# A change to a kernel

A Trainium2 kernel in raw Bass. Each change is traced through the code before it is run; then its result is given, and at the end why.

## The inputs

The reference program's inputs, by name, type and shape:

~~~text
x: float32 [16, 224, 512]
ctx_1024: float32 [16, 750, 512]
L0_attn_wq: float32 [512, 512]
L0_attn_aq: float32 [16, 512]
L0_attn_bq: float32 [512, 16]
L0_attn_wk: float32 [512, 512]
L0_attn_ak: float32 [16, 512]
L0_attn_bk: float32 [512, 16]
L0_attn_wv: float32 [512, 512]
L0_attn_av: float32 [16, 512]
L0_attn_bv: float32 [512, 16]
L0_attn_wo: float32 [512, 512]
L0_attn_ao: float32 [16, 512]
L0_attn_bo: float32 [512, 16]
L0_xattn_sa_wq: float32 [512, 512]
L0_xattn_sa_bq: float32 [512]
L0_xattn_sa_wk: float32 [512, 512]
L0_xattn_sa_bk: float32 [512]
L0_xattn_sa_wv: float32 [512, 512]
L0_xattn_sa_bv: float32 [512]
L0_xattn_ln1_g: float32 [512]
L0_xattn_ln1_b: float32 [512]
L0_xattn_ca_wq: float32 [512, 512]
L0_xattn_ca_bq: float32 [512]
L0_xattn_ca_wk: float32 [512, 512]
L0_xattn_ca_bk: float32 [512]
L0_xattn_ca_wv: float32 [512, 512]
L0_xattn_ca_bv: float32 [512]
L0_xattn_ln2_g: float32 [512]
L0_xattn_ln2_b: float32 [512]
L0_xattn_fc1_w: float32 [512, 2048]
L0_xattn_fc1_b: float32 [2048]
L0_xattn_fc2_w: float32 [2048, 512]
L0_xattn_fc2_b: float32 [512]
L0_xattn_ln3_g: float32 [512]
L0_xattn_ln3_b: float32 [512]
L0_ffn_w1: float32 [2048, 512]
L0_ffn_b1: float32 [2048]
L0_ffn_w2: float32 [512, 2048]
L0_ffn_b2: float32 [512]
~~~

## The kernel

This version passes the check below. Parts that the changes do not touch are left out, as marked.

~~~python
from contextlib import ExitStack
import math
import concourse.bass as bass
from concourse import mybir
ALU = mybir.AluOpType
ACT = mybir.ActivationFunctionType
AX = mybir.AxisListType
F32 = mybir.dt.float32
F16 = mybir.dt.float16
BF16 = mybir.dt.bfloat16
P = 128
D = 512
DC = D // P
T = 224
HD = 32
GH = P // HD
G = D // P
TILES = (0, T - P)
S_X, S_WEIGHT = 4.0, 16.0
S_STACK = S_X * S_WEIGHT
S_ACT = 16.0
# ... lines 22 to 24 left out
S_QK = S_STACK * S_STACK
ROOT = math.sqrt(HD)
EXP_SCALE = 1.0 / (S_QK * ROOT)
# ... lines 28 to 31 left out
VW = 2 * HD + 1
ST_RING = 3
FF = 2048
KC_CROSS = 125
KT_PAD = 752
# ... lines 37 to 81 left out
def wait(eng, sem, value):
    if not isinstance(value, int) or value > 0:
        eng.wait_ge(sem, value)
def wait_apart(eng, sem, value, passed):
    wait(eng, sem, value)
# ... lines 87 to 91 left out
class WeightSplit:
    RING, PS_RING = 4, 3
    def __init__(self, sem, pieces, loras, stage, ab, ps):
        self.pieces, self.loras, self.stage, self.ab, self.ps = pieces, loras, stage, ab, ps
# ... lines 96 to 98 left out
    def bank(self, n):
        return self.ps[:, 2 * (n % self.PS_RING):2 * (n % self.PS_RING) + 2, :]
    def sync(self, sp):
        for n, (src, _, _) in enumerate(self.pieces):
# ... lines 103 to 105 left out
    def tensor(self, pe):
        pe.wait_ge(self.ab_loaded, 32 * len(self.loras))
        for n in range(len(self.pieces)):
            if n >= self.PS_RING:
                pe.wait_ge(self.merged, n - self.PS_RING + 1)
            for c in range(2):
                at = (n % 2 * 2 + c) * P
                last = pe.matmul(self.bank(n)[:, c, :], self.ab[:, n // 2, 0, at:at + P], self.ab[:, n // 2, 1, :],
                                 start=True, stop=True)
            last.then_inc(self.lora_full, 1)
    def scalar_start(self, act):
        for n, lora in enumerate(self.loras):
            for k in range(2):
                act.dma_start(self.ab[:, n, k, :], lora[k]).then_inc(self.ab_loaded, 16)
    def scalar(self, act):
        for n, (_, hi, _) in enumerate(self.pieces):
            act.wait_ge(self.merged, n + 1)
            act.mul(hi, self.stage[:, n % self.RING], S_WEIGHT).then_inc(self.w_hi_done, 1)
    def vector(self, dve):
        def low(n):
# ... lines 126 to 129 left out
        for n in range(len(self.pieces)):
# ... lines 131 to 133 left out
            dve.scalar_tensor_tensor(stage, self.bank(n), 1.0 / 16, stage, ALU.mult, ALU.add).then_inc(self.merged, 1)
            if n:
                low(n - 1)
        low(len(self.pieces) - 1)
class Preparation:
    def __init__(self, sem, small, pieces, memory, sums):
# ... lines 140 to 149 left out
        for k, (kind, *_) in enumerate(pieces):
# ... lines 151 to 199 left out
    def vector(self, dve, m):
# ... lines 201 to 203 left out
        if self.pieces[k][0] == "sum":
            column = self.pieces[k][2]
            dve.wait_ge(self.loaded[k % 2], self.loads[k % 2][k // 2] + 16)
            dve.tensor_reduce(self.sums[:, column:column + 1], self.rows[:, k % 2, :], AX.X, ALU.add,
                              apply_absolute_value=True).then_inc(self.summed, 1)
        elif self.pieces[k][0] == "mean" and self.pieces[k][1] == 3:
            dve.wait_ge(self.sums_in, 16)
            sums = self.rows.rearrange("p s n -> p (s n)").rearrange("p (k w i) -> p w k i", w=2, i=8)
            dve.tensor_reduce(self.inverse, sums, AX.XY, ALU.add).then_inc(self.mean_step, 1)
# ... lines 213 to 217 left out
    def gpsimd(self, pool, m):
# ... lines 219 to 224 left out
        wait(pool, self.stored[place], self.stores[place][k // 2])
# ... lines 226 to 241 left out
class Memory:
    def __init__(self, nc, st):
        def sb(name, shape, dt=F32):
            return st.enter_context(nc.sbuf_tensor(f"at_{name}", shape, dt))
        self.sb = sb
        first, second = self.first, self.second = sb("w_first", [P, 8192]), sb("w_second", [P, 6144])
        early, prep, masks = sb("early", [P, 4096]), sb("prep", [P, 4096]), sb("masks", [P, 4 * KT_PAD])
        stacks, values = self.stacks_flat, self.values_flat = sb("stacks", [P, 6 * 1792], F16), sb("values", [P, 6 * 520], F16)
        self.early, self.prep, self.masks = early, prep, masks
        def halves(space, cols):
            return [space[:, n * cols * 2:(n + 1) * cols * 2].bitcast(F16).rearrange("p (c n) -> p c n", c=DC)
                    for n in range(2)]
        self.weights = [halves(first, 2048), halves(second, 1536), halves(first, 1536)]
        self.stage = early[:, :].rearrange("p (r c n) -> p r c n", r=4, c=2)
        self.ab = prep[0:16, :].rearrange("p (n k m) -> p n k m", n=4, k=2)
        self.c_rows = early[:, 0:3072].rearrange("p (c d) -> p c d", d=D)
        self.x_parts = early[0:T // 2, 3072:4096].bitcast(F16).rearrange("p (t i d) -> p t i d", i=2, t=2)
        self.c_parts = prep[:, 0:3072].bitcast(F16).rearrange("p (c i d) -> p c i d", i=2, d=D)
        small = masks[:, :].bitcast(F16)
        self.ot = small[:, 0:1792].rearrange("p (i c t) -> p i c t", i=2, c=DC)
        self.mask_eye = small[:, 1792:1920]
        self.mask_q = small[:, 1920:2144]
        self.mask_k = small[0:T // 2, 2368:2816].rearrange("p (c k) -> p c k", c=2)
        self.ct = [space.bitcast(F16).rearrange("p (i c k) -> p i c k", i=2, c=DC)
                   for space in (masks[:, 0:4 * KT_PAD], second[:, 0:4 * KT_PAD])]
        self.x_rows, self.x_res = sb("x_rows", [P, 2, 2, D]), sb("x_res", [P, 2, 2, D])
        self.xt_flat, self.proj_flat = sb("xt", [P, 1792]), sb("proj", [P, 2048])
        self.xt = self.xt_flat[:, :].bitcast(F16).rearrange("p (b i c t) -> p b i c t", b=2, i=2, c=DC)
        self.proj = self.proj_flat[:, 0:1948].bitcast(F16).rearrange("p (g n) -> p g n", g=2)
        def stack(flat, keys):
            return flat[0:97].rearrange("p (h n) -> p h n", h=GH, n=T + keys)
        def value(flat, chunk, chunks):
            return flat[0:chunk].rearrange("p (c h v) -> p c h v", c=chunks, h=GH)
        self.stacks = [stack(stacks[:, s * 1792:(s + 1) * 1792], T) for s in range(6)]
        self.values = [value(values[:, s * 520:(s + 1) * 520], T // 2, 2) for s in range(6)]
        self.cross_stacks = [stack(flat, 6 * KC_CROSS) for flat in (
            first[:, 6144:8092].bitcast(F16), second[:, 3008:4956].bitcast(F16),
            stacks[:, 3896:7792], stacks[:, 0:3896])]
        self.cross_values = [value(flat, KC_CROSS, 6) for flat in (
# ... lines 281 to 286 stand in the diff
        self.o_sum = sb("o_sum", [P, 2, GH, HD])
        self.rden = sb("rden", [P, 2, 2, GH])
        self.o = self.o_flat[:, :].rearrange("p (b t d) -> p b t d", b=2, t=2)
        self.yn_flat = sb("yn", [P, 2 * D])
        self.z, self.yn, self.y = sb("z", [P, 2, D]), self.yn_flat[:, :].rearrange("p (t d) -> p t d", t=2), sb("y", [P, 2, D])
        self.mx = [sb("mx", [P, 6, 2, GH]), sb("mx_cross", [P, 4, 2, GH])]
        self.mrow = sb("mrow", [GH, 2, T], F16)
        self.stats, self.mv = sb("stats", [P, 2, 6]), sb("mv", [P, 2, 2])
        self.ve, self.rstd = sb("ve", [P, 2]), sb("rstd", [P, 2])
        self.neghalf = sb("neghalf", [P, 2])
        self.ident = sb("ident", [P, P])
        self.v_bias, self.gain, self.shift = sb("v_bias", [P, D]), sb("gain", [P, D]), sb("shift", [P, D])
        self.b2_row = sb("b2_row", [P, D])
# ... lines 300 to 305 stand in the diff
        self.number, self.jobs = {}, []
        self.full_index, self.hi_index, self.free_index = {}, {}, {}
    def take_bank(self, layer, job):
        self.number[job] = len(self.jobs)
        self.jobs.append((layer, job))
    def add(self, layer, job, moved_out, split):
        self.take_bank(layer, job)
        self.full_index[job] = len(self.full_index)
        if moved_out:
            self.free_index[job] = len(self.free_index)
        if split:
            self.hi_index[job] = len(self.hi_index)
    def bank(self, *job):
        return self.number[job] % 2
    def bank_released(self, *job):
        if self.number[job] < 2:
            return None
        layer, last = self.jobs[self.number[job] - 2]
        return layer.released(*last)
class Signals:
    def __init__(self, sem):
        self.x_rows_in = [sem("x_rows_in0"), sem("x_rows_in1")]
        self.x_res_in = [sem("x_res_in0"), sem("x_res_in1")]
        self.proj_full, self.proj_hi, self.proj_free = sem("proj_full"), sem("proj_hi"), sem("proj_free")
        self.spilled = [sem("spilled0"), sem("spilled1")]
        self.stacked = [sem("stacked0"), sem("stacked1")]
        self.mrow_in = [sem("mrow_in0"), sem("mrow_in1")]
        self.qk_full, self.max_done = sem("qk_full"), sem("max_done")
        self.st_full, self.exp_done, self.lo_done, self.pv_done = (
            sem("st_full"), sem("exp_done"), sem("lo_done"), sem("pv_done"))
        self.pv_evac, self.rden_done, self.osum_done, self.o_done = (
            sem("pv_evac"), sem("rden_done"), sem("osum_done"), sem("o_done"))
        self.stats_done, self.mv_done = sem("stats_done"), sem("mv_done")
        self.ve_done, self.rstd_done = sem("ve_done"), sem("rstd_done")
        self.yn_done, self.stored = sem("yn_done"), sem("stored")
        self.w_in, self.z_done, self.res_done = sem("w_in"), sem("z_done"), sem("res_done")
        self.yg_done, self.y_done = sem("yg_done"), sem("y_done")
        self.v_bias_in, self.gain_in = sem("v_bias_in"), sem("gain_in")
# ... lines 344 to 349 left out
class Attention:
    STACK_DMAS = 4
    def __init__(self, nc, signals, index, tag, mem, jobs, x_in, kv_in, x_out, w, biases, norm, before):
        self.index, self.tag, self.mem, self.jobs, self.before = index, tag, mem, jobs, before
        self.x_in, self.kv_in, self.x_out, self.w, self.biases, self.norm = x_in, kv_in, x_out, w, biases, norm
        self.NB = x_in.shape[0]
        self.b0, self.b_end = index * self.NB, (index + 1) * self.NB
        self.cross, self.causal = kv_in is not None, before is None
        self.has_wo = self.causal
        self.KT = kv_in.shape[1] if self.cross else T
        self.NCH = 6 if self.cross else 2
        self.KC = self.KT // self.NCH
# ... lines 362 to 364 left out
        self.P_COLS = T + P if self.causal else 2 * T
# ... lines 366 to 368 left out
        self.stacks, self.values = (mem.cross_stacks, mem.cross_values) if self.cross else (mem.stacks, mem.values)
        self.RING = len(self.stacks)
        self.tile0, self.pair0 = (0, 0) if before is None else (before.tile_end, before.pair_end)
        self.tile_end = self.tile0 + G * self.NB * self.QTILES
        self.pair_end = self.pair0 + G * self.NB * self.PAIRS
        sb = mem.sb
        self.mx, self.mrow = mem.mx[1 if self.cross else 0], mem.mrow
        self.stats, self.mv, self.ve, self.rstd = mem.stats, mem.mv, mem.ve, mem.rstd
        self.spill = nc.dram_tensor(f"{tag}_spill", [2, P, 2 * T + 2 * self.KT], F16).ap()
        s = signals
        if biases is not None:
            self.b_cols, self.b_cols_done = sb(f"{tag}_b_cols", [P, 2, G]), s.b_cols_done
# ... lines 381 to 383 left out
        self.qk_full, self.max_done = s.qk_full, s.max_done
        self.st_full, self.exp_done, self.lo_done, self.pv_done = s.st_full, s.exp_done, s.lo_done, s.pv_done
# ... lines 386 to 399 left out
        else:
            self.UNIT_JOBS, self.LAST_K, self.LAST_V = ["qk", "v0"], "qk", "v0"
            self.HALVED = ["qk", "v0", "y0", "y1"]
            self.IN_JOBS = ["x0", "x1"]
        self.OUT_JOBS = ["ot0", "ot1", "y0", "y1"] if self.has_wo else []
        self.UNSPLIT_JOBS = ["y0", "y1"] if self.cross else ["y0", "y1", "row"]
        self.ALL_JOBS = ([] if self.cross else self.IN_JOBS) + self.OUT_JOBS + self.UNIT_JOBS + ["row"]
        self.full_index, self.hi_index, self.free_index = jobs.full_index, jobs.hi_index, jobs.free_index
    def index_job(self, kind, b, g, n):
        if kind in self.ALL_JOBS and n != "first half":
            self.jobs.add(self, (kind, b, g), not self.by_scalar(kind), kind not in self.UNSPLIT_JOBS)
    def halves_of(self, kind, b, g):
        if kind in self.HALVED:
            yield self, kind, b, g, "first half"
        yield self, kind, b, g, 0
    def inputs(self, b):
        return [(self, kind, self.b0 + b, 0, 0) for kind in self.IN_JOBS]
    def unit(self, u):
        b, g = self.b0 + u // G, u % G
        for kind in self.UNIT_JOBS:
            yield from self.halves_of(kind, b, g)
            if kind == self.LAST_K:
                yield self, "spill", b, g, 0
        yield self, "stack", b, g, 0
    def maxima(self, u):
        return [(self, "max", self.b0 + u // G, u % G, n) for n in range(self.QTILES)]
    def no(self, b, g, per_unit, n):
        return (G * b + g) * per_unit + n
    def tile(self, b, g, n):
        return self.tile0 + (G * (b - self.b0) + g) * self.QTILES + n
    def pair(self, b, g, n):
        return self.pair0 + (G * (b - self.b0) + g) * self.PAIRS + n
    def place(self, b, g):
        return (G * b + g) % self.RING
    def back(self, b, batches):
        return self if b - batches >= self.b0 else self.before
    def qs(self, b, g):
        return self.stacks[self.place(b, g)][:, :, 0:T]
    def ks(self, b, g):
# ... lines 439 to 446 stand in the diff
        if self.by_scalar(kind):
            return self.proj_hi, self.hi_index[kind, b, g] + 1
        return self.proj_free, self.free_index[kind, b, g] + 1
    def inputs_in(self, b, kind):
        if not self.cross:
            return [self.released("x1", b, 0)]
        turn = (b - self.b0) // 2 + 1
        return [(self.xt_in[b % 2], 32 * turn) if kind == "q" else (self.ct_in[b % 2], 96 * turn)]
    def projected(self, b):
        return max(self.full_index[kind, b, G - 1] + 1 for kind in self.UNIT_JOBS)
    def first_stacked(self, b, g):
        return min((self.full_index[kind, b, g], kind) for kind in self.UNIT_JOBS if kind[0] in "qk")[1]
    def first_projected(self, b, g):
        return min((self.full_index[kind, b, g], kind) for kind in self.UNIT_JOBS)[1]
    def last_projected(self):
        return max(self.full_index[kind, self.b_end - 1, G - 1] + 1 for kind in self.UNIT_JOBS)
    def all_projected(self, b, g):
        return max(self.free_index[kind, b, g] + 1 for kind in self.UNIT_JOBS if kind[0] in "qk")
    def stack_count(self, b, g, own):
        return 16 * self.STACK_DMAS * ((G * b + g) // 2 + own)
    def destination(self, kind, b, g, part):
        mem, KC, NCH, KT = self.mem, self.KC, self.NCH, self.KT
        if kind in ("x0", "x1"):
            k = int(kind[1])
            return mem.xt[:, b % 2, part, 2 * k:2 * k + 2, :], P, 2 * T, dict(c=2)
        if kind in ("ot0", "ot1"):
            k = int(kind[2])
            return mem.ot[:, part, 2 * k:2 * k + 2, :], P, 2 * T, dict(c=2)
        proj = mem.proj[:, g % 2, 0:2 * T + 2 * KT]
        q_at, k_at = ((T + KT, T), (0, 2 * T + KT))[part]
        if kind == "qk":
            quarters = proj.rearrange("p (w n) -> p w n", n=T)
            return quarters[:, 2:0:-1, :] if part == 0 else quarters[:, 0:4:3, :], P, 2 * T, dict(c=2)
        if kind == "q":
            return proj[:, q_at:q_at + T], P, T, None
        if kind[0] == "k":
            n = KT // 2
# ... lines 484 to 486 left out
        cols = slice(0, HD) if part == 0 else slice(HD + 1, VW)
        return self.vs(b, g)[:, c0:c1, :, cols], KC, (c1 - c0) * P, dict(c=c1 - c0, h=GH)
    def source(self, kind, b, g, bank):
        _, parts, n, dims = self.destination(kind, b, g, 0)
        ps = self.mem.ps_proj[0:parts, bank, 0:n]
        if dims is None:
            return ps
        if "h" in dims:
            return ps.rearrange("p (c h t) -> p c h t", **dims)
        return ps.rearrange("p (c t) -> p c t", **dims)
    def job_scale(self, kind):
        return S_X if kind[0] in "xo" else 1.0
    def parts_of(self, kind, b, g, bank):
        hi, lo, ps = self.destination(kind, b, g, 0)[0], self.destination(kind, b, g, 1)[0], self.source(kind, b, g, bank)
        if self.biases is None or kind[0] not in "qk":
            return [(hi, lo, ps, None)]
        if kind == "qk":
            return [(hi[:, i, :], lo[:, i, :], ps[:, i, :], self.b_cols[:, i, g:g + 1]) for i in range(2)]
        which = 0 if kind == "q" else 1
        return [(hi, lo, ps, self.b_cols[:, which, g:g + 1])]
    def o_view(self, g, c0, c1):
        return self.mem.o_raw[:, g % 2, :, :].rearrange("p t (h v) -> p t h v", h=GH)[:, :, :, c0:c1]
    def sync(self, sp, kind, b, g, n):
        mem, before = self.mem, self.before
        if kind == "load":
# ... lines 512 to 517 left out
            for t, q0 in enumerate(TILES):
# ... lines 519 to 521 left out
        elif kind == "load c":
            if b == self.b0:
                sp.wait_ge(self.rows_clear, 1)
            wait(sp, self.c_split, 3 * (b - self.b0 - 1) + n + 1 if b > self.b0 else 0)
# ... lines 526 to 529 left out
            else:
                for c in (4, 5):
                    n_rows = min(P, self.KT - c * P)
                    sp.dma_start(mem.c_rows[0:n_rows, c, :], rows[c * P:c * P + n_rows, :]).then_inc(self.c_rows_in[n], 16)
        elif self.cross and kind in ("x0", "x1"):
# ... lines 535 to 541 left out
        elif self.cross and kind in self.IN_JOBS:
# ... lines 543 to 552 left out
        elif kind == "residual":
# ... lines 554 to 559 left out
            for t, q0 in enumerate(TILES):
                sp.dma_start(mem.x_res[:, b % 2, t, :], self.x_in[b - self.b0, q0:q0 + P, :]).then_inc(self.x_res_in[b % 2], 16)
        elif kind == "spill":
            sp.wait_ge(self.proj_free, self.all_projected(b, g))
            wait(sp, self.stacked[g % 2], self.stack_count(b, g, 0))
            sp.dma_start(self.spill[g % 2], mem.proj[:, g % 2, 0:2 * T + 2 * self.KT]).then_inc(self.spilled[g % 2], 16)
        elif kind == "stack":
            sp.wait_ge(self.spilled[g % 2], 16 * ((G * b + g) // 2 + 1))
            width = T + self.KT
            heads, to = self.spill[g % 2].rearrange("(h d) n -> d h n", d=HD), self.stacks[self.place(b, g)]
# ... lines 570 to 574 left out
        elif kind == "row":
            sp.wait_ge(*self.released(kind, b, g))
            sp.dma_start(self.qs(b, g)[96:97], self.mrow[:, g % 2, :]).then_inc(self.mrow_in[g % 2], 16)
# ... lines 578 to 596 left out
    def transposes(self, pe, bank, n, tiles):
        for rows, chunks, at in tiles:
            for c in range(chunks):
                k = rows.shape[0]
                last = pe.transpose(self.mem.ps_proj[:, bank, c * n + at:c * n + at + k],
                                    rows[:, c * P:(c + 1) * P], self.mem.ident[0:k, 0:k])
        return last
    def split_product(self, pe, out, left, right, halves=(0, 1)):
        for c in range(DC):
            if c // (DC // 2) in halves:
                for n, (i, j) in enumerate(((0, 0), (0, 1), (1, 0))):
# ... lines 608 to 610 left out
    def project(self, pe, kind, b, g, bank, n, halves):
        mem, w, KC, KT = self.mem, self.w_part, self.KC, self.KT
        xt = mem.xt[:, b % 2]
        kvt = mem.ct[b % 2] if self.cross else xt
        if kind[0] == "v":
# ... lines 616 to 618 left out
            if kind in self.HALVED:
                wanted = wanted[:len(wanted) // 2] if n == "first half" else wanted[len(wanted) // 2:]
            for c_ in wanted:
                out = mem.ps_proj[0:KC, bank, (c_ - c0) * P:(c_ - c0 + 1) * P]
                last = self.split_product(pe, out, lambda i, c: kvt[:, i, c, c_ * KC:(c_ + 1) * KC],
                                          lambda j, c: w[j][:, c, col:col + P])
            return last
        wanted = {"q": [(0, xt, 0, T, 0)], "k0": [(D, kvt, 0, KT // 2, 0)], "k1": [(D, kvt, KT // 2, KT // 2, 0)],
                  "qk": [(0, xt, 0, T, 0), (D, xt, 0, T, T)]}[kind]
        parts = halves
        if kind == "qk":
            wanted, parts = [wanted[i] for i in halves], (0, 1)
        for w0, rows, t0, nt, at in wanted:
            col = w0 + g * P
            out = mem.ps_proj[:, bank, at:at + nt]
# ... lines 634 to 636 left out
    def tensor(self, pe, kind, b, g, n):
        mem, QTILES, HALF = self.mem, self.QTILES, self.HALF
        KC, KT, NCH = self.KC, self.KT, self.NCH
        if kind in self.ALL_JOBS:
            bank = self.jobs.bank(kind, b, g)
            halves = (0, 1) if kind not in self.HALVED else (0,) if n == "first half" else (1,)
            if 0 in halves:
                bank_released = self.jobs.bank_released(kind, b, g)
                if bank_released is not None:
                    pe.wait_ge(*bank_released)
            if kind in ("x0", "x1"):
                if kind == "x0":
                    pe.wait_ge(self.x_rows_in[b % 2], 32 * (b // 2 + 1))
                c0 = 2 * int(kind[1]) * P
                last = self.transposes(pe, bank, T, [(mem.x_rows[:, b % 2, t, c0:c0 + 2 * P], 2, q0)
                                                     for t, q0 in enumerate(TILES)])
            elif kind in ("ot0", "ot1"):
                pe.wait_ge(self.o_done, self.no(b, G - 1, 1, 1))
                c0 = 2 * int(kind[2]) * P
                last = self.transposes(pe, bank, T, [(mem.o[:, b % 2, t, c0:c0 + 2 * P], 2, q0)
                                                     for t, q0 in enumerate(TILES)])
            elif kind == "row":
                pe.wait_ge(self.max_done, self.tile(b, g, QTILES))
                rows = self.MAX_ROWS
                for t, q0 in enumerate(self.MAX_TILES[0:2]):
                    last = pe.transpose(mem.ps_proj[0:GH, bank, q0:q0 + rows], self.mx[0:rows, self.place(b, g), t, :],
                                        mem.ident[0:rows, 0:rows])
            elif kind in ("y0", "y1"):
                if b == self.b0:
                    pe.wait_ge(self.first_weights.w_lo_done, 8)
                pe.wait_ge(self.proj_free, self.free_index["ot1", b, 0] + 1)
                q0 = TILES[int(kind[1])]
                last = self.split_product(pe, mem.ps_proj[:, bank, :], lambda i, c: mem.ot[:, i, c, q0:q0 + P],
                                          lambda j, c: self.w_part[j][:, c, 3 * D:4 * D], halves=halves)
            else:
                if b == self.b0 and g == 0 and 0 in halves and kind == self.first_projected(b, g):
                    if self.causal:
                        pe.wait_ge(self.first_weights.w_lo_done, 6)
                    else:
                        pe.wait_ge(self.w_in, 32 * self.index)
                for inputs in self.inputs_in(b, kind):
                    pe.wait_ge(*inputs)
                last = self.project(pe, kind, b, g, bank, n, halves)
            if 1 in halves:
                last.then_inc(self.proj_full, 1)
        elif kind == "max":
# ... lines 683 to 694 stand in the diff
                rows, keys = self.MAX_ROWS, (T // 2 if self.causal else T, T)
                out = mem.ps_qk[0:rows, n % 2, 0:2 * T].rearrange("p (t k) -> p t k", t=2)
                if self.causal and b == self.b0 and g == 0 and n < 2:
                    pe.matmul(out[:, 0, T // 2:T], mem.mask_eye[:, 0:rows], mem.mask_q[:, T // 2:T], start=True, stop=True)
                for t, q0 in enumerate(self.MAX_TILES[0:2]):
                    last = pe.matmul(out[:, t, 0:keys[t]], qs[0:96, n, q0:q0 + rows], ks[0:96, n, 0:keys[t]],
                                     start=True, stop=not self.causal)
                    if self.causal:
                        last = pe.matmul(out[:, t, q0:q0 + rows], mem.mask_eye[:, 0:rows], mem.mask_q[:, 0:rows],
                                         start=False, stop=True)
            last.then_inc(self.qk_full, 1)
        elif kind == "scores":
            qs, ks = self.qs(b, g), self.ks(b, g)
            if n == 0:
# ... lines 709 to 720 stand in the diff
                last = pe.matmul(late[:, P - KC:P], ks[:, h, KC:T], qs[:, h, KC:T], start=False, stop=True)
# ... lines 722 to 728 stand in the diff
            vs = self.vs(b, g)
            if n % HALF == 0:
                wait(pe, self.pv_evac, self.no(b, g, 2, n // HALF))
            if n == 0:
                pe.wait_ge(self.proj_free, self.free_index[self.LAST_V, b, g] + 1)
            pe.wait_ge(self.lo_done, self.pair(b, g, n + 1))
            h, c0 = n // (NCH // 2), 2 * (n % (NCH // 2))
            for c in (c0, c0 + 1):
                for t, q0 in enumerate(TILES):
                    at = (c - c0) * T + q0
                    if self.causal and c == 1:
                        if t == 0:
                            continue
                        at = T
                    both = [(mem.p_hi[0:KC, n % 4, at:at + P], VW), (mem.p_lo[0:KC, n % 4, at:at + P], HD + 1)]
                    for k, (left, cols) in enumerate(both if c == 0 else both[::-1]):
                        at_h = h % 2 * VW
                        last = pe.matmul(mem.ps_pv[:, t, at_h:at_h + cols], left, vs[:, c, h, 0:cols],
                                         start=n % HALF == 0 and c == 0 and t == 0 and k == 0,
                                         stop=n % HALF == HALF - 1 and c == NCH - 1 and t == 1 and k == 1)
            last.then_inc(self.pv_done, 1)
    def scalar(self, act, kind, b, g, n):
        mem, HALF = self.mem, self.HALF
        if n == "first half":
            return
        if kind in self.ALL_JOBS and self.by_scalar(kind):
            act.wait_ge(self.proj_full, self.full_index[kind, b, g] + 1)
            wait(act, self.mrow_in[g % 2], 16 * ((G * b + g) // 2))
            act.activation(self.mrow[:, g % 2, :], mem.ps_proj[0:GH, self.jobs.bank(kind, b, g), 0:T], ACT.Copy, bias=LIFT,
                           scale=-1.0 / S_QK).then_inc(self.proj_hi, 1)
        elif kind in self.ALL_JOBS and kind not in self.UNSPLIT_JOBS:
            if kind[0] in "qk" and kind == self.first_stacked(b, g):
                wait(act, self.spilled[g % 2], 16 * ((G * b + g) // 2))
            act.wait_ge(self.proj_full, self.full_index[kind, b, g] + 1)
            for hi, _, ps, bias in self.parts_of(kind, b, g, self.jobs.bank(kind, b, g)):
                if bias is None:
                    last = act.mul(hi, ps, self.job_scale(kind))
                else:
                    if b == self.b0 and g == 0:
                        act.wait_ge(self.b_cols_done, self.index)
                    last = act.activation(hi, ps, ACT.Identity, bias=bias)
            last.then_inc(self.proj_hi, 1)
        elif kind == "scores":
# ... lines 772 to 780 stand in the diff
                wait(act, self.osum_done, self.no(b, g, 1, -1))
                wait(act, self.rden_done, self.no(b, g, 1, -1))
            act.copy(mem.o_raw[:, g % 2, :, 2 * VW * n:2 * VW * (n + 1)], mem.ps_pv).then_inc(self.pv_evac, 1)
    def vector(self, dve, kind, b, g, n):
        mem, before = self.mem, self.before
        if n == "first half":
            return
        if kind in self.ALL_JOBS and not self.by_scalar(kind):
            bank = self.jobs.bank(kind, b, g)
            if kind[0] == "y":
                t = int(kind[1])
                dve.wait_ge(self.proj_full, self.full_index[kind, b, g] + 1)
                if t == 0:
                    wait(dve, self.yn_done, 2 * b)
                    dve.wait_ge(self.x_res_in[b % 2], 32 * (b // 2 + 1))
                dve.scalar_tensor_tensor(mem.z[:, t, :], mem.ps_proj[:, bank, :], 1.0 / S_STACK, mem.x_res[:, b % 2, t, :],
                                         ALU.mult, ALU.add).then_inc(self.proj_free, 1)
            elif kind == "row":
                dve.wait_ge(self.proj_full, self.full_index[kind, b, g] + 1)
                wait(dve, self.mrow_in[g % 2], 16 * ((G * b + g) // 2))
                dve.tensor_scalar(self.mrow[:, g % 2, :], mem.ps_proj[0:GH, bank, 0:T], -1.0 / S_QK, LIFT,
                                  ALU.mult, ALU.add).then_inc(self.proj_free, 1)
            else:
                dve.wait_ge(self.proj_hi, self.hi_index[kind, b, g] + 1)
                for hi, lo, ps, bias in self.parts_of(kind, b, g, bank):
                    if bias is None:
                        last = dve.scalar_tensor_tensor(lo, ps, self.job_scale(kind), hi, ALU.mult, ALU.subtract)
                    else:
                        last = dve.scalar_tensor_tensor(lo, ps, bias, hi, ALU.add, ALU.subtract)
                last.then_inc(self.proj_free, 1)
        elif kind == "max":
            dve.wait_ge(self.qk_full, self.tile(b, g, n + 1))
# ... lines 813 to 819 stand in the diff
                dve.tensor_reduce(self.mx[0:rows, at, :, n], mem.ps_qk[0:rows, n % 2, 0:2 * T].rearrange("p (t k) -> p t k", t=2),
                                  AX.X, ALU.max).then_inc(self.max_done, 1)
# ... lines 822 to 828 stand in the diff
            wait(dve, self.o_done, self.no(b, g, 1, -1))
            dve.reciprocal(mem.rden[:, g % 2, :, :].unsqueeze(3), self.o_view(g, HD, HD + 1)).then_inc(self.rden_done, 1)
        elif kind == "norm":
            if self.has_wo:
                dve.wait_ge(self.proj_free, self.free_index["y1", b, 0] + 1)
            else:
                dve.wait_ge(self.z_done, b - self.NB + 1)
            for t in range(2):
                dve.bn_stats(self.stats[:, t, :], mem.z[:, t, :]).then_inc(self.stats_done, 1)
            wait(dve, self.yn_done, 2 * b)
            dve.wait_ge(self.stats_done, 2 * b + 2)
            for t in range(2):
                dve.bn_aggr(self.mv[:, t, :], self.stats[:, t, :]).then_inc(self.mv_done, 1)
        elif kind == "set slot":
            if g >= 2:
                dve.wait_ge(self.pv_done, before.pair_end)
            elif g == 1 or n == 1:
                dve.wait_ge(self.proj_full, before.last_projected())
            if n == 0:
                dve.memset(self.ks(b, g)[96:97], S_QK).then_inc(self.slots_set, 1)
            else:
                dve.memset(self.vs(b, g)[:, :, :, HD:HD + 1], S_STACK).then_inc(self.slots_set, 1)
        elif kind == "clear rows":
            dve.memset(mem.c_rows[96:P, 5, :], 0.0).then_inc(self.rows_clear, 1)
        elif kind == "apply":
            dve.wait_ge(self.rstd_done, b + 1)
            if self.norm is None:
                wait(dve, self.stored, 32 * b)
            else:
                wait(dve, self.y_done, b - self.NB)
            for t in range(2):
                dve.tensor_scalar((mem.y if self.norm is None else mem.yn)[:, t, :], mem.z[:, t, :], self.mv[:, t, 0:1],
                                  self.rstd[:, t:t + 1], ALU.subtract, ALU.mult).then_inc(self.yn_done, 1)
    def gpsimd(self, pool, kind, b, g, n):
        mem, at = self.mem, b - self.b0
        if kind == "split x":
            pool.wait_ge(self.x_rows_in[b % 2], 32 * (b // 2 + 1))
            if at >= 1:
# ... lines 867 to 886 left out
        elif kind == "evacuate" and n == 1:
            u = G * b + g
            pool.wait_ge(self.pv_evac, self.no(b, g, 2, 2))
            wait(pool, self.o_done, u)
# ... lines 891 to 910 left out
            if g == G - 1 and not self.has_wo:
                pool.wait_ge(self.o_done, u + 1)
                pool.wait_ge(self.res_done, b - self.NB + 1)
                wait(pool, self.yn_done, 2 * b)
# ... lines 915 to 921 left out
        elif kind == "apply" and self.norm is not None:
# ... lines 923 to 925 left out
            wait(pool, self.stored, 32 * b)
# ... lines 927 to 931 left out
class FeedForward:
    ROWS = 2 * P
    FC, FB = FF // P, FF // 512
    def __init__(self, sem, mem, jobs, cross, x_in, x_skip, x_out, fc1, fc2, bit1, bit2, bit_biases, norm, b1_cols, b2_in,
                 w_mean):
        self.mem, self.jobs, self.cross = mem, jobs, cross
# ... lines 938 to 940 left out
        self.last = self.NB - 1
# ... lines 942 to 963 left out
        self.counts, self.at, self.g_index = dict.fromkeys(self.STEPS, 0), {}, {}
    def views(self, mem):
# ... lines 966 to 968 left out
        self.f1 = [[mem.early[:, 1024 * q:1024 * q + 1024].bitcast(F16).rearrange("p (c n) -> p c n", c=DC)
# ... lines 970 to 989 left out
        at = 0
# ... lines 991 to 1003 left out
    def step(self, b):
        def of(kind, at, tiles=(0, 1), n=0):
            return self, kind, at, tiles, n
        now, late, later, soon = 0 <= b < self.NB, 0 <= b - 1 < self.NB, 0 <= b - 2 < self.NB, b + 1 < self.NB
        if 0 < b and soon:
            yield of("load", b + 1)
        for n in range(self.FC // 2):
# ... lines 1011 to 1017 left out
            if late and n < len(chain) and chain[n] is not None:
# ... lines 1019 to 1021 left out
            elif late and n == self.FC // 2 - 1:
# ... lines 1023 to 1026 left out
        for n in range(2 * self.FB + 1):
            if late and n < 2 * self.FB:
# ... lines 1029 to 1031 left out
            if late and n > 0:
# ... lines 1033 to 1040 left out
        if late:
# ... lines 1042 to 1102 left out
    def sync(self, sp, kind, b, tiles, n):
        cross = self.cross
# ... lines 1105 to 1112 left out
        elif kind == "f2 in":
            sp.wait_ge(cross.proj_full, cross.last_projected())
            sp.wait_ge(cross.pv_done, cross.pair(cross.b_end - 1, 2, 0))
# ... lines 1116 to 1150 left out
        elif kind == "hq in":
            for t in tiles:
                sp.wait_ge(self.h_dve, self.done("h_dve", "h_round", b, t))
                wait(sp, self.d_full, 2 * (b - 1) + t + 1 if b > 0 else 0)
# ... lines 1155 to 1159 left out
    def tensor(self, pe, kind, b, tiles, n):
        mem, ROWS, FB, FC = self.mem, self.ROWS, self.FB, self.FC
        if kind in self.F_JOBS:
            j, bank = self.F_JOBS.index(kind), self.jobs.bank(kind, b, 0)
            ps = mem.ps_proj[:, bank, :]
            if n == 0:
                pe.wait_ge(*self.jobs.bank_released(kind, b, 0))
            if j < 2:
                if j == 0:
                    pe.wait_ge(self.x_rows_in[b % 2], 32 * (b // 2 + 1))
                for t in range(2):
                    for c in range(2):
                        last = pe.transpose(ps[:, c * ROWS + t * P:c * ROWS + (t + 1) * P],
                                            self.x_rows[:, b % 2, t, (2 * j + c) * P:(2 * j + c + 1) * P], mem.ident[:, :])
            else:
# ... lines 1175 to 1180 left out
                out = ps[:, f * ROWS:(f + 1) * ROWS]
                for c in range(n % 2 * 2, n % 2 * 2 + 2):
                    for k, (w, x) in enumerate(((0, 0), (0, 1), (1, 0))):
# ... lines 1184 to 1187 left out
        elif kind in self.C0_PARTS or kind == "c1":
# ... lines 1189 to 1194 left out
            if t == 0 and chunks[0] == 0:
                if b == 0:
                    pe.wait_ge(self.cross.max_done, self.cross.tile_end)
# ... lines 1198 to 1200 left out
            for c in chunks:
                for k, (x, w) in enumerate(((0, 0), (0, 1), (1, 0))):
# ... lines 1203 to 1206 left out
        elif kind in self.G_JOBS:
            index, bank = self.g_index[kind, b, tiles[0]], self.g_bank(kind, b, tiles[0])
            if index == 0:
                pe.wait_ge(self.cross.lo_done, self.cross.pair_end)
            wait(pe, self.g_free, index - 1)
# ... lines 1212 to 1215 left out
            for c in range(DC):
                last = pe.matmul(mem.ps_g[:, bank, :], self.xqt[:, c, t * P:(t + 1) * P],
                                 self.w1[:, c, 512 * f:512 * (f + 1)], start=c == 0, stop=c == DC - 1)
            last.then_inc(self.g_full, 1)
        elif kind in ("d0", "d1"):
# ... lines 1221 to 1225 left out
            wait(pe, self.z2_done, 2 * b + t - 1)
# ... lines 1227 to 1230 left out
    def scalar(self, act, kind, b, tiles, n):
        mem, ROWS, FB = self.mem, self.ROWS, self.FB
        if kind[0] == "f" and kind[1] != "x" and n < 3:
            return
        if kind in self.F_JOBS:
            j, number = self.F_JOBS.index(kind), self.f_number(kind, b)
            src = mem.ps_proj[:, self.jobs.bank(kind, b, 0), :]
            act.wait_ge(self.f_full, number + 1)
            wait(act, self.f_lo, number - 1)
            if j < 2:
                act.activation(self.full[:, j % 2, :], src, ACT.Copy, scale=S_ACT)
                act.activation(self.xt[:, 0, 2 * j:2 * j + 2, :], src.rearrange("p (c t) -> p c t", c=2), ACT.Copy,
                               scale=S_ACT).then_inc(self.f_free, 1)
            else:
                for f in range(2):
                    cols, chunk = slice(f * ROWS, (f + 1) * ROWS), 2 * (j - 2) + f
                    bias = self.b1_cols[:, chunk:chunk + 1]
                    act.activation(self.full[:, j % 2, cols], src[:, cols], ACT.Relu, bias=bias, scale=RESPLIT)
                    last = act.activation(self.ht[:, 0, chunk, :], src[:, cols], ACT.Relu, bias=bias, scale=RESPLIT)
                last.then_inc(self.f_free, 1)
        elif kind == "x5":
            act.wait_ge(self.x_dve, self.done("x_dve", "apply5", b, tiles[0]))
            for t in tiles:
                wait(act, self.xqt_in[t], 16 * b)
# ... lines 1255 to 1257 left out
        elif kind[0:4] == "gelu":
# ... lines 1259 to 1263 left out
            wait(act, self.hqt_in[t], 16 * b if k % FB == 0 else 0)
# ... lines 1265 to 1281 left out
    def scales(self, dve, which, chain, first, pool_chain, pool_count, columns, tiles):
        at = slice(tiles[0], tiles[-1] + 1)
        ms, rms, peak, clipped, inverse, to_int, to_real = (a[:, which, at] for a in (
            self.ms, self.rms, self.peak, self.clipped, self.inverse, self.to_int, self.to_real))
        self.link(dve, dve.tensor_reduce(ms, self.square_sum[:, which, at, 0:columns], AX.X, ALU.add), chain, first + 1)
# ... lines 1287 to 1293 left out
    def vector(self, dve, kind, b, tiles, n):
        mem, FB, z = self.mem, self.FB, self.z
# ... lines 1296 to 1324 left out
        elif kind == "apply5":
            dve.wait_ge(self.x_pool, self.done("x_pool", "norm5", b, tiles[0]))
            if b < self.last:
                wait(dve, self.z2_done, 2 * b)
            self.link(dve, self.normalize(dve, self.x5(b), z, 1, tiles), self.x_dve, self.done("x_dve", kind, b, tiles[0]))
        elif kind == "x5":
            at = slice(tiles[0], tiles[-1] + 1)
            self.link(dve, dve.tensor_reduce(self.peak[:, 0, at], self.x5(b)[:, at, :], AX.X, ALU.max,
# ... lines 1333 to 1343 left out
        elif kind in self.G_JOBS:
            k, t = int(kind[1]), tiles[0]
            cols = slice(512 * (k % FB), 512 * (k % FB + 1))
# ... lines 1347 to 1349 left out
            dve.scalar_tensor_tensor(self.hg[t][:, cols], mem.ps_g[:, self.g_bank(kind, b, t), :], self.to_real[:, 0, t:t + 1],
                                     self.bb1[:, cols], ALU.mult, ALU.add).then_inc(self.g_free, 1)
        elif kind[0:4] == "gelu":
            k, t = int(kind[4]), tiles[0]
            dve.wait_ge(self.gelu_done, 2 * FB * b + k + 1)
            dve.tensor_reduce(self.top[:, t, k % FB:k % FB + 1], self.hg[t][:, 512 * (k % FB):512 * (k % FB + 1)], AX.X,
                              ALU.max, apply_absolute_value=True).then_inc(self.h_dve, 1)
        elif kind == "h_scale":
# ... lines 1358 to 1360 left out
            self.link(dve, dve.tensor_reduce(self.peak[:, 1, at], self.top[:, at, :], AX.X, ALU.max), self.h_dve, first + 1)
# ... lines 1362 to 1380 left out
        elif kind == "apply6":
            dve.wait_ge(self.y_pool, self.done("y_pool", "last", b, tiles[0]))
            wait(dve, self.stored, 32 * b)
            self.normalize(dve, self.y, self.z2, 2, tiles).then_inc(self.y_dve, 1)
    def root(self, pool, which, chain, first, tiles):
        at = slice(tiles[0], tiles[-1] + 1)
# ... lines 1387 to 1391 left out
        mem, at, t0 = self.mem, slice(tiles[0], tiles[-1] + 1) if tiles else None, tiles[0] if tiles else None
# ... lines 1393 to 1432 left out
def pipeline(nc, sems, x, ctx, x1, x2, x3, out, attn, loras, sa_parts, sa_bias, ln1, ca_parts, ca_bias, ln2, f1_parts, fc1_b,
             f2_parts, fc2_b, ln3, w1, bit1_b, w2, bit2_b, prep, sums):
    st = ExitStack()
    def sem(name):
        return sems.enter_context(nc.semaphore(f"at_{name}"))
    with st:
        mem, jobs, signals = Memory(nc, st), Jobs(), Signals(sem)
        causal = Attention(nc, signals, 0, "causal", mem, jobs, x, None, x1, attn, None, None, None)
        own = Attention(nc, signals, 1, "self", mem, jobs, x1, None, x2, sa_parts, sa_bias, ln1, causal)
        cross = Attention(nc, signals, 2, "cross", mem, jobs, x2, ctx, x3, ca_parts, ca_bias, ln2, own)
        layers, NB = [causal, own, cross], x.shape[0]
        pieces = []
        for n, d in enumerate(attn):
# ... lines 1446 to 1449 left out
        preparation = Preparation(sem, lambda name, shape: mem.sb(name, shape)[:, :], prep, mem.prep, sums)
        masks_clear, const_pool, const_dve = sem("masks_clear"), sem("const_pool"), sem("const_dve")
        b_cols_in, b_cols_done, b2_in = signals.b_cols_in, signals.b_cols_done, sem("b2_in")
        b1_cols = mem.sb("b1_cols", [P, FF // P])
# ... lines 1454 to 1459 left out
        def step(layer, b, g):
# ... lines 1461 to 1467 left out
            for token in table.order[g]:
                kind, n = token.rstrip("0123456789"), token[len(token.rstrip("0123456789")):]
                part, n = 0, int(n or 0)
                if token[:-1] in table.HALVED:
                    token, part = token[:-1], "first half" if token[-1] == "a" else 0
                if kind == "S":
                    at, what = resolve(b, g + (0 if n >= layer.AHEAD else 1)), ("scores", n)
# ... lines 1475 to 1484 left out
                elif token in layer.IN_JOBS:
                    late = layer.cross and g == 0
                    at, what = None if late and b == layer.b0 else resolve(b + (1 if late else 2)), (token, part)
# ... lines 1488 to 1510 left out
        def start():
# ... lines 1512 to 1528 left out
            for n in range(causal.AHEAD):
                yield causal, "scores", 0, 0, n
        def spread(work, among):
            for n, event in enumerate(among):
                yield from work[n * len(work) // len(among):(n + 1) * len(work) // len(among)]
                yield event
        def change():
# ... lines 1536 to 1550 left out
            early = cross.inputs(0) + list(cross.unit(0)) + list(cross.unit(1))
            yield from spread(early, rest)
# ... lines 1553 to 1565 left out
            for n in range(cross.AHEAD):
                yield cross, "scores", b0, 0, n
        def turnover():
# ... lines 1569 to 1575 left out
            at = [n for n, event in enumerate(events) if event[1] == "c0 part 0"][0]
            first, rest = [of("fx0", 0, 0, 1), of("fx1", 0, 0, 1)] + events[:at], events[at:]
            steps = [list(step(cross, last, g)) for g in (1, 2, 3)]
            rows = [n for n, event in enumerate(steps[1]) if event[1] == "row"][0]
# ... lines 1580 to 1609 left out
        last = cross.b_end - 1
# ... lines 1611 to 1623 left out
        block = st.enter_context(nc.Block())
# ... lines 1625 to 1669 left out
        def _(dve):
            for slot in mem.stacks:
                dve.memset(slot[96:97, :, T:], S_QK)
            for n, slot in enumerate(mem.values):
# ... lines 1674 to 1711 left out
def decoder_layer(nc, x, ctx, attn, loras, sa, sa_bias, ln1, ca, ca_bias, ln2, fc1, fc1_b, fc2, fc2_b, ln3,
# ... lines 1713 to 1718 left out
    sa_parts, ca_parts, f2_parts = ([scratch(f"{n}_{part}", [P, cols]) for part in ("hi", "lo")]
                                    for n, cols in (("sa", DC * 3 * D), ("ca", DC * 3 * D), ("f2", FF // P * D)))
# ... lines 1721 to 1724 left out
    for mats, parts in ((sa, sa_parts), (ca, ca_parts)):
        for n, m in enumerate(mats):
# ... lines 1727 to 1737 left out
    for which, (m, to) in enumerate(((in_rows(bit1), w1), (in_rows(bit2), w2))):
        for k in range(8):
            c, cols = (k // 4 * 2, slice(512 * (k % 4), 512 * (k % 4 + 1))) if which == 0 else (2 * k, slice(0, D))
            add.append(("sum", m[:, c:c + 2, cols], 8 * which + k))
            round_.append(("round", m[:, c:c + 2, cols], which, to[:, c:c + 2, cols]))
# ... lines 1743 to 1778 left out
~~~

## The check

Each version is built for the chip and then run in the instruction-level simulator with its race detector on. The run must end, and the outputs must be finite and agree with the reference within bounds. A version can fail by a data race, a semaphore race, a deadlock, NaN or inf, wrong values, a read of memory that it has not written, or a refusal by the build. The simulator fills memory that was never written with NaN and refuses most reads of bytes that still belong to an earlier tile.

## Change 1, to the kernel above

~~~diff
--- before.py
+++ after.py
@@ -281,6 +281,7 @@
             second[:, 4956:5736].bitcast(F16), prep[:, 3072:3852].bitcast(F16),
             values[:, 1560:3120], values[:, 0:1560])]
         self.p_flat, self.o_raw_flat, self.o_flat = sb("p", [P, 1792]), sb("o_raw", [P, 2048]), sb("o", [P, 2048])
+        self.p_full = [stacks[:, n:n + 4 * T].bitcast(F32) for n in (7792, 8688, 9584)] + [sb("p_full", [P, 2 * T])[:, :]]
         self.p_hi, self.p_lo = (self.p_flat[:, n * 896:(n + 1) * 896].bitcast(F16).rearrange("p (r t) -> p r t", r=4)
                                 for n in range(2))
         self.o_raw = self.o_raw_flat[:, 0:1040].rearrange("p (g t v) -> p g t v", g=2, t=2)
@@ -300,6 +301,7 @@
         ps = st.enter_context(nc.psum_tensor("at_ps", [P, 8, 512], F32))
         self.ps_proj, self.ps_qk, self.ps_st, self.ps_lora = ps[:, 0:2, :], ps[:, 2:4, :], ps[:, 4:7, :], ps[:, 2:8, :]
         self.ps_c, self.ps_g, self.ps_d = ps[:, 2:4, :], ps[:, 4:6, :], ps[:, 6:8, :]
+        self.cross_qk, self.cross_st = ps[:, 2:5, :], ps[:, 5:7, :]
         self.ps_pv = ps[:, 7, 0:2 * 2 * VW].rearrange("p (t v) -> p t v", t=2)
 class Jobs:
     def __init__(self):
@@ -439,8 +441,22 @@
         return self.stacks[self.place(b, g)][:, :, T:]
     def vs(self, b, g):
         return self.values[self.place(b, g)]
-    def st_bank(self, b, g, n):
-        return self.pair(b, g, n) % ST_RING
+    def st(self, b, g, n):
+        if self.cross:
+            return self.mem.cross_st[0:self.KC, self.pair(b, g, n) % 2, 0:self.P_COLS]
+        return self.mem.ps_st[0:self.KC, self.pair(b, g, n) % ST_RING, 0:self.P_COLS]
+    def st_released(self, b, g, n):
+        pair = self.pair(b, g, n)
+        if not self.cross:
+            return self.lo_done, pair - ST_RING + 1
+        return (self.exp_done, pair - 1) if pair - self.pair0 >= 2 else (self.lo_done, self.pair0)
+    def exps(self, b, g, n):
+        return self.mem.p_full[self.pair(b, g, n) % 4][0:self.KC, :] if self.cross else self.st(b, g, n)
+    def qk_banks(self, b, g, n):
+        return 2 * (self.tile(b, g, n) % 2), 1
+    def qk(self, b, g, n):
+        low, high = sorted(self.qk_banks(b, g, n))
+        return self.mem.cross_qk[:, low:high + 1, 0:self.KT // 2]
     def by_scalar(self, kind):
         return self.cross and kind == "row"
     def released(self, kind, b, g):
@@ -683,12 +699,16 @@
             qs, ks = self.qs(b, g), self.ks(b, g)
             if n == 0:
                 pe.wait_ge(self.stacked[g % 2], self.stack_count(b, g, 1))
-            if self.cross or n == 0 and g == 0 and b == self.b0:
-                wait(pe, self.max_done, self.tile(b, g, n))
+            if n == 0 and g == 0 and b == self.b0:
+                wait(pe, self.max_done, self.tile0)
+                if self.cross:
+                    pe.wait_ge(self.lo_done, self.pair0)
             if self.cross:
                 h, t = n // 2, n % 2
-                for half in range(2):
-                    last = pe.matmul(mem.ps_qk[:, half, 0:KT // 2], qs[0:96, h, TILES[t]:TILES[t] + P],
+                for half, bank in enumerate(self.qk_banks(b, g, n)):
+                    if half == 1:
+                        wait(pe, self.max_done, self.tile(b, g, n))
+                    last = pe.matmul(mem.cross_qk[:, bank, 0:KT // 2], qs[0:96, h, TILES[t]:TILES[t] + P],
                                      ks[0:96, h, half * KT // 2:(half + 1) * KT // 2], start=True, stop=True)
             else:
                 wait(pe, self.max_done, self.tile(b, g, n) - 1)
@@ -709,12 +729,11 @@
                 pe.wait_ge(self.mrow_in[g % 2], 16 * ((G * b + g) // 2 + 1))
                 if self.cross and b == self.b0:
                     pe.wait_ge(self.slots_set, 2 * g + 2)
-            m = self.pair(b, g, n)
-            wait(pe, self.lo_done, m - ST_RING + 1)
-            bank = self.st_bank(b, g, n)
+            wait(pe, *self.st_released(b, g, n))
+            st = self.st(b, g, n)
             h, c0 = n // (NCH // 2), 2 * (n % (NCH // 2))
             if self.causal:
-                early, late = mem.ps_st[0:KC, bank, 0:T], mem.ps_st[0:KC, bank, T:T + P]
+                early, late = st[:, 0:T], st[:, T:T + P]
                 pe.matmul(early, ks[:, h, 0:KC], qs[:, h, 0:T], start=True, stop=False)
                 pe.matmul(early[:, 0:KC], mem.mask_eye[0:KC, 0:KC], mem.mask_k[:, 0, 0:KC], start=False, stop=True)
                 pe.matmul(late, mem.mask_eye[0:KC, 0:KC], mem.mask_k[:, 1, T - P:T], start=True, stop=False)
@@ -722,7 +741,7 @@
             else:
                 for c in (c0, c0 + 1):
                     at = (c - c0) * T
-                    last = pe.matmul(mem.ps_st[0:KC, bank, at:at + T], ks[:, h, c * KC:(c + 1) * KC], qs[:, h, 0:T],
+                    last = pe.matmul(st[:, at:at + T], ks[:, h, c * KC:(c + 1) * KC], qs[:, h, 0:T],
                                      start=True, stop=True)
             last.then_inc(self.st_full, 1)
         elif kind == "values":
@@ -772,9 +791,9 @@
             m = self.pair(b, g, n)
             act.wait_ge(self.st_full, m + 1)
             wait(act, self.pv_done, m - 3)
-            scores = mem.ps_st[0:self.KC, self.st_bank(b, g, n), 0:self.P_COLS]
+            scores = self.st(b, g, n)
             act.activation(mem.p_hi[0:self.KC, n % 4, 0:self.P_COLS], scores, ACT.Exp, scale=EXP_SCALE)
-            act.activation(scores, scores, ACT.Exp, scale=EXP_SCALE).then_inc(self.exp_done, 1)
+            act.activation(self.exps(b, g, n), scores, ACT.Exp, scale=EXP_SCALE).then_inc(self.exp_done, 1)
         elif kind == "evacuate":
             act.wait_ge(self.pv_done, self.pair(b, g, HALF * (n + 1)))
             if n == 0:
@@ -813,7 +832,7 @@
             at = self.place(b, g)
             if self.cross:
                 h, t = n // 2, n % 2
-                dve.tensor_reduce(self.mx[:, at, t, h:h + 1], mem.ps_qk[:, :, 0:self.KT // 2], AX.XY, ALU.max
+                dve.tensor_reduce(self.mx[:, at, t, h:h + 1], self.qk(b, g, n), AX.XY, ALU.max
                                   ).then_inc(self.max_done, 1)
             else:
                 rows = self.MAX_ROWS
@@ -822,7 +841,7 @@
         elif kind == "scores":
             dve.wait_ge(self.exp_done, self.pair(b, g, n + 1))
             cols = slice(0, self.P_COLS)
-            dve.tensor_tensor(mem.p_lo[0:self.KC, n % 4, cols], mem.ps_st[0:self.KC, self.st_bank(b, g, n), cols],
+            dve.tensor_tensor(mem.p_lo[0:self.KC, n % 4, cols], self.exps(b, g, n)[:, cols],
                               mem.p_hi[0:self.KC, n % 4, cols], ALU.subtract).then_inc(self.lo_done, 1)
         elif kind == "evacuate" and n == 1:
             dve.wait_ge(self.pv_evac, self.no(b, g, 2, 2))
~~~

### Trace

1. The hunks in order.
 - Memory: `p_full`, four F32 areas of 448 columns. Three are views of `stacks` at F16 columns 7792, 8688 and 9584, and one is a new tensor.
 - Memory: `cross_qk` = PSUM banks 2 to 4, `cross_st` = banks 5 and 6.
 - Attention: `st`, `st_released`, `exps`, `qk_banks`, `qk` replace `st_bank`.
 - `tensor` "max": the `max_done` wait moves between the two halves, a `lo_done` wait is added for the first cross tile, and banks change.
 - `tensor` "scores": release wait and bank view.
 - `scalar` "scores": the second exp of a cross pair goes to SBUF.
 - `vector` "max" and "scores": sources follow.

2. Shapes and bounds. 4 * 224 = 896 F16 columns make 448 F32 columns, which is `P_COLS` = 2T for cross. The views end at 9584 + 896 = 10480, below 6 * 1792 = 10752. Byte offsets 15584, 17376 and 19168 are multiples of 4, so the fp32 start rule in the Trainium skill's SBUF page holds. `cross_stacks` use columns 0 to 7792 of `stacks`, so no live cross stack is overlapped. `[0:self.KC, :]` gives 125 x 448, matching `scores`.

3. Space. Printed tensors, bytes per partition: first 32768, second 24576, early and prep 32768, masks 12032, stacks 21504, values 6240, x_rows and x_res 16384, xt 7168, proj 8192, p 7168, o_raw and o 16384, yn, z and y 12288. That is 197472. Add mx 320, mrow 896, ident 512, four rows of 8192 in all, o_sum 1024, rden 64 and about 200 of columns: about 208680. The new 1792 gives about 210470, against about 208 KiB. About 2.3 KB remain for small tensors in omitted lines (Preparation's). The total cannot be closed, but it is not shown to be exceeded.

4. Max banks. An even tile uses (0, 1), an odd one (2, 1), relative to bank 2: physical (2, 3) and (4, 3). Is the private bank free when half 0 is written without a wait? Tile k half 0 reuses the bank of tile k-2. While issuing tile k-1, PE passed `wait(pe, self.max_done, self.tile(b, g, n))` with value k-1, so reductions 0 to k-2 are finished. For the shared bank 3, half 1 of tile k waits for k reductions, so tile k-1 is read out. While DVE reads tile k-1, PE half 0 of tile k writes the opposite outer bank: banks 2, 3 against 4, or 3, 4 against 2. No collision of bank and quadrant. Across a unit boundary `tile` runs on continuously, so the argument is unchanged.

5. DVE view. `sorted((2, 1))` gives 1 and 2, slice 1:3; the even case gives 0:2. Both are 128 x 2 x 375 and reduce over XY. `qk_full` is raised by the last matmul of half 1. Matmuls complete in program order by the TensorE page of the Trainium skill, so half 0 has landed too. One PSUM input is legal on VectorE.

6. First cross tile. Banks 2 and 3 were own's `ps_qk`, freed by `max_done` at `tile0`. Bank 4 was own's score bank, last read by DVE's subtraction; `lo_done` at `pair0` covers every own pair. Whether tile0 is even or odd, both waits precede half 0. Can this wait deadlock? It would if this max stood on PE before own's last "scores". The visible part of `change()` spreads `cross.inputs(0)`, `unit(0)` and `unit(1)` over `rest`, and these yield no "max" events. Where the maxima are yielded is in omitted lines, between that and `for n in range(cross.AHEAD)`. The printed order is consistent with own's scores coming first, but the exact place is not shown.

7. Score banks. Cross pair m uses bank 5 or 6 by m % 2. For m - pair0 = 0 or 1 the wait is `lo_done` >= pair0: own's ring of banks 4 to 6 is all read. For m - pair0 = 2 the wait is `exp_done` >= pair0 + 1, the exp of pair0, which held the same bank. A middle trip, offset 7, waits for pair0 + 6, which means offset 5 is finished. The increment sits on the second ACTIVATE, and ScalarE's queue is strict FIFO. DVE no longer reads these banks for cross because `exps` returns `p_full`. So the weaker wait suffices. Are the first two waits circular? Own's lo steps depend on own's scores, which precede cross scores.

8. Ring of `p_full`. ACT writes slot m % 4; the previous reader is DVE's subtraction of pair m-4. ACT waits `pv_done` >= m-3, so the values matmul of pair m-4 is done, and that matmul waited `lo_done` for m-3 pairs. The subtraction of m-4 is thus ordered before the overwrite. At m = pair0 + 4 the values become `pv_done` >= pair0 + 1: closed. DVE's read waits `exp_done` >= m+1, after the write, so no unwritten bytes are read.

9. First use of the `stacks` tail. Own slots 4 and 5 occupy columns 7168 to 10752. Their readers are own's max and scores matmuls on PE, and their writers are stack and row DMAs, which PE waited for. ACT's first cross exp waits `st_full` for a cross matmul, behind all own matmuls in PE order. Both directions are ordered. Initial memsets on the same rows are far earlier and were consumed by own's matmuls.

10. DVE subtraction for cross now has two SBUF inputs, both starting at partition 0, fp32 and F16. They share a quadrant, so the hang condition of the VectorE page is not met. `p_lo` reuse is still guarded through `exp_done` after `pv_done`. For causal and self, `exps` is the old PSUM view; `[:, cols]` only repeats its width. Causal `early` and `late` cover 0:224 and 224:352 of 352 columns, as before.

11. FeedForward. `ps_c` (banks 2, 3) waits `max_done` at `tile_end`. `ps_g` (banks 4, 5) waits `lo_done` at `pair_end`; bank 4 was now also read by max reductions. The last unit's scores need `mrow_in`, then row, then `max_done` for its tiles, so `lo_done` at `pair_end` implies bank 4 is read out. Bank 5 was read by exps, each before its lo. `ps_d` has waits in omitted lines and touches bank 6 much later in the chain.
 Does FeedForward place anything in the `stacks` tail, which used to be idle during cross? `views` is omitted. The printed `f2 in` waits `pair(cross.b_end - 1, 2, 0)`, the end of units 0 and 1, which suits the `first` and `second` regions. The tail cannot be settled from printed lines.

12. Weighing. The riskiest new access is ACT's write of `p_full` into the old slots 4 and 5. It is closed by `act.wait_ge(self.st_full, m + 1)` at entry and `wait(act, self.pv_done, m - 3)` in steady state. The bank rotation closes by the mid-tile `max_done` wait. What remains is unseen: the place of the first cross maxima, FeedForward's use of the tail, and about 2.3 KB of space. No printed line shows a fault, so the forecast is a pass.

Verdict before the run: it passes the check (chance of passing: 75 in 100).

### Result

The version passed the check. It also gave the right result on a Trainium2 chip.

## Why change 1 passed

A near version failed with a data race:

~~~text
PsumBankConflict: PSUM bank conflict (core 0): DVE READ(at_ps) and the earlier PE WRITE(at_ps) both use PSUM bank 3, partitions 0-31, and nothing orders them: the earlier instruction is PE instruction #14080 and engine DVE is only synchronized with PE instructions through #14073.
Prior Instruction I-20998 :  PE Matmult out=[dt.float32@at_ps_set+1792:[[4096, 128], [1, 250]]] in=[dt.float16@at_w_first_set+12512:[[16384, 96], [1, 250]], dt.float16@at_w_first_set+12384:[[16384, 96], [1, 128]]] start_tensor_calc=True stop_tensor_calc=True tile_size=(128, 128) tile_position=(0, 0) 
[cut]
~~~

From that version to this one:

~~~diff
--- before.py
+++ after.py
@@ -302,7 +302,5 @@
         self.ps_proj, self.ps_qk, self.ps_st, self.ps_lora = ps[:, 0:2, :], ps[:, 2:4, :], ps[:, 4:7, :], ps[:, 2:8, :]
         self.ps_c, self.ps_g, self.ps_d = ps[:, 2:4, :], ps[:, 4:6, :], ps[:, 6:8, :]
-        self.cross_qk = [half.rearrange("p (k n) -> p k n", k=3) for half in (
-            ps[:, 2:5, :].rearrange("p b n -> p (b n)")[:, 768 * n:768 * (n + 1)] for n in range(2))]
-        self.cross_st = ps[:, 5:7, :]
+        self.cross_qk, self.cross_st = ps[:, 2:5, :], ps[:, 5:7, :]
         self.ps_pv = ps[:, 7, 0:2 * 2 * VW].rearrange("p (t v) -> p t v", t=2)
 class Jobs:
@@ -455,6 +453,9 @@
     def exps(self, b, g, n):
         return self.mem.p_full[self.pair(b, g, n) % 4][0:self.KC, :] if self.cross else self.st(b, g, n)
+    def qk_banks(self, b, g, n):
+        return 2 * (self.tile(b, g, n) % 2), 1
     def qk(self, b, g, n):
-        return self.mem.cross_qk[self.tile(b, g, n) % 2][:, :, 0:self.KT // 3]
+        low, high = sorted(self.qk_banks(b, g, n))
+        return self.mem.cross_qk[:, low:high + 1, 0:self.KT // 2]
     def by_scalar(self, kind):
         return self.cross and kind == "row"
@@ -704,10 +705,10 @@
                     pe.wait_ge(self.lo_done, self.pair0)
             if self.cross:
-                if self.tile(b, g, n) - self.tile0 >= 2:
-                    pe.wait_ge(self.max_done, self.tile(b, g, n) - 1)
                 h, t = n // 2, n % 2
-                for k in range(3):
-                    last = pe.matmul(self.qk(b, g, n)[:, k, :], qs[0:96, h, TILES[t]:TILES[t] + P],
-                                     ks[0:96, h, k * KT // 3:(k + 1) * KT // 3], start=True, stop=True)
+                for half, bank in enumerate(self.qk_banks(b, g, n)):
+                    if half == 1:
+                        wait(pe, self.max_done, self.tile(b, g, n))
+                    last = pe.matmul(mem.cross_qk[:, bank, 0:KT // 2], qs[0:96, h, TILES[t]:TILES[t] + P],
+                                     ks[0:96, h, half * KT // 2:(half + 1) * KT // 2], start=True, stop=True)
             else:
                 wait(pe, self.max_done, self.tile(b, g, n) - 1)
~~~

The likeliest break is bank 3. It serves every cross tile, while tiles alternate between banks 2 and 4 for their other half. `wait(pe, self.max_done, self.tile(b, g, n))` stands before half 1, the only half in bank 3. Tile k therefore enters bank 3 only after the reduction of tile k-1. Half 0 goes to the bank of tile k-2, whose reduction the wait inside tile k-1 already covered.

The near version packed two 768-column buffers into three 512-column banks. The first covered bank 2 and the lower half of bank 3, the second the upper half of bank 3 and bank 4. Its wait was `self.tile(b, g, n) - 1`, and only from the third cross tile on, so the reduction of tile k-1 could still be reading. The message's write starts at column 1792 = 1024 + 768: the first 250-column piece of the second buffer, in bank 3. DVE was ordered only through PE #14073 and the write is #14080, so the read is very likely the preceding tile's reduction, in other columns.

The deciding rule is on the Trainium skill's PSUM page, and the message applies it: two engines must not touch one bank and quadrant at once, disjoint columns included. The page measured TensorE-write against VectorE-read as an error on trn2. The near version's chip behaviour is not run.

The trace in hindsight. The forecast was right. Step 4 decided it: even tiles use banks 2 and 3, odd tiles 4 and 3, and half 1 of tile k waits for k reductions. The byte sum of step 3 recounts to 197472, then about 208680 and 210470 against about 208 KiB. The result settles for this build that the tensors fit, that the first cross maxima cause no deadlock, and that no simulator-visible conflict hits the `stacks` tail. Steps 3, 6, 9 and 11 rested partly on left-out lines, for space, event order (step 9 assumes own's matmuls come first on PE) and FeedForward's views; step 7 likewise assumed own's scores come first.

To carry over. When a change repacks matmul outputs so that alternating PSUM buffers share a bank, check the wait before each write per bank and quadrant, not per column range: the shared bank needs the immediately preceding tile's reader finished, while the private banks need only the reader of the tile two back.
